# Moving a seventh embedding table from per-row gathers to the one-hot matmul path, with the step schedule adjusted

A Trainium2 kernel in raw Bass, reviewed for correctness before it was run.

## The reference

~~~python
import numpy as np
import jax
import jax.numpy as jnp
def _softmax(x, axis=-1):
    return jax.nn.softmax(x, axis=axis)
def _gelu(x):
    return jax.nn.gelu(x, approximate=True)
def _silu(x):
    return jax.nn.silu(x)
def _sigmoid(x):
    return jax.nn.sigmoid(x)
def _layernorm(x, axis=-1, eps=1e-05):
    m = jnp.mean(x, axis=axis, keepdims=True)
    v = jnp.var(x, axis=axis, keepdims=True)
    return (x - m) / jnp.sqrt(v + eps)
def _scatter_add(tgt, idx, src, axis=0):
    return tgt.at[idx].add(src)
def _segment_sum(src, seg, n):
    return jax.ops.segment_sum(src, seg, n)
kernel_name = 'mk_dlrm_tower_d1_rec_r8_c0b0ef'
def setup_inputs(seed: int=0):
    np.random.seed(seed)
    _w = jnp.asarray
    def _rec_inputs():
        import jax
        import jax.numpy as jnp
        _tk = jax.random.key(seed)
        ids = jnp.stack([jax.random.randint(jax.random.fold_in(_tk, 200 + f), (512,), 0, v, jnp.int32) for f, v in enumerate([1000, 1000, 12500, 1250, 12500, 125000, 1250, 1000, 12500, 12500, 1000, 12500, 12500, 12500, 1250, 1250, 12500, 12500, 1000, 1000, 1000, 1000, 1000, 1000, 1000, 1000])], axis=1)
        tbl_0 = 0.05 * jax.random.normal(jax.random.fold_in(_tk, 500 + 0), (1000, 128), jnp.float32)
        tbl_1 = 0.05 * jax.random.normal(jax.random.fold_in(_tk, 500 + 1), (1000, 128), jnp.float32)
        tbl_2 = 0.05 * jax.random.normal(jax.random.fold_in(_tk, 500 + 2), (12500, 128), jnp.float32)
        tbl_3 = 0.05 * jax.random.normal(jax.random.fold_in(_tk, 500 + 3), (1250, 128), jnp.float32)
        tbl_4 = 0.05 * jax.random.normal(jax.random.fold_in(_tk, 500 + 4), (12500, 128), jnp.float32)
        tbl_5 = 0.05 * jax.random.normal(jax.random.fold_in(_tk, 500 + 5), (125000, 128), jnp.float32)
        tbl_6 = 0.05 * jax.random.normal(jax.random.fold_in(_tk, 500 + 6), (1250, 128), jnp.float32)
        tbl_7 = 0.05 * jax.random.normal(jax.random.fold_in(_tk, 500 + 7), (1000, 128), jnp.float32)
        tbl_8 = 0.05 * jax.random.normal(jax.random.fold_in(_tk, 500 + 8), (12500, 128), jnp.float32)
        tbl_9 = 0.05 * jax.random.normal(jax.random.fold_in(_tk, 500 + 9), (12500, 128), jnp.float32)
        tbl_10 = 0.05 * jax.random.normal(jax.random.fold_in(_tk, 500 + 10), (1000, 128), jnp.float32)
        tbl_11 = 0.05 * jax.random.normal(jax.random.fold_in(_tk, 500 + 11), (12500, 128), jnp.float32)
        tbl_12 = 0.05 * jax.random.normal(jax.random.fold_in(_tk, 500 + 12), (12500, 128), jnp.float32)
        tbl_13 = 0.05 * jax.random.normal(jax.random.fold_in(_tk, 500 + 13), (12500, 128), jnp.float32)
        tbl_14 = 0.05 * jax.random.normal(jax.random.fold_in(_tk, 500 + 14), (1250, 128), jnp.float32)
        tbl_15 = 0.05 * jax.random.normal(jax.random.fold_in(_tk, 500 + 15), (1250, 128), jnp.float32)
        tbl_16 = 0.05 * jax.random.normal(jax.random.fold_in(_tk, 500 + 16), (12500, 128), jnp.float32)
        tbl_17 = 0.05 * jax.random.normal(jax.random.fold_in(_tk, 500 + 17), (12500, 128), jnp.float32)
        tbl_18 = 0.05 * jax.random.normal(jax.random.fold_in(_tk, 500 + 18), (1000, 128), jnp.float32)
        tbl_19 = 0.05 * jax.random.normal(jax.random.fold_in(_tk, 500 + 19), (1000, 128), jnp.float32)
        tbl_20 = 0.05 * jax.random.normal(jax.random.fold_in(_tk, 500 + 20), (1000, 128), jnp.float32)
        tbl_21 = 0.05 * jax.random.normal(jax.random.fold_in(_tk, 500 + 21), (1000, 128), jnp.float32)
        tbl_22 = 0.05 * jax.random.normal(jax.random.fold_in(_tk, 500 + 22), (1000, 128), jnp.float32)
        tbl_23 = 0.05 * jax.random.normal(jax.random.fold_in(_tk, 500 + 23), (1000, 128), jnp.float32)
        tbl_24 = 0.05 * jax.random.normal(jax.random.fold_in(_tk, 500 + 24), (1000, 128), jnp.float32)
        tbl_25 = 0.05 * jax.random.normal(jax.random.fold_in(_tk, 500 + 25), (1000, 128), jnp.float32)
        _rk = jax.random.fold_in(_tk, 7)
        r_dense_proj = -0.000520686 + 1.00062 * jax.random.normal(jax.random.fold_in(_rk, 101), (512, 128), jnp.float32)
        W_top1 = 0.0405887 * jax.random.normal(jax.random.fold_in(_tk, 801), (607, 512), jnp.float32)
        W_top2 = 0.0441942 * jax.random.normal(jax.random.fold_in(_tk, 802), (512, 256), jnp.float32)
        W_top3 = 0.0625 * jax.random.normal(jax.random.fold_in(_tk, 803), (256, 1), jnp.float32)
        b_top1 = jnp.zeros((512,), jnp.float32)
        b_top2 = jnp.zeros((256,), jnp.float32)
        return (r_dense_proj, ids, tbl_0, tbl_1, tbl_2, tbl_3, tbl_4, tbl_5, tbl_6, tbl_7, tbl_8, tbl_9, tbl_10, tbl_11, tbl_12, tbl_13, tbl_14, tbl_15, tbl_16, tbl_17, tbl_18, tbl_19, tbl_20, tbl_21, tbl_22, tbl_23, tbl_24, tbl_25, W_top1, b_top1, W_top2, b_top2, W_top3)
    r_dense_proj, ids, tbl_0, tbl_1, tbl_2, tbl_3, tbl_4, tbl_5, tbl_6, tbl_7, tbl_8, tbl_9, tbl_10, tbl_11, tbl_12, tbl_13, tbl_14, tbl_15, tbl_16, tbl_17, tbl_18, tbl_19, tbl_20, tbl_21, tbl_22, tbl_23, tbl_24, tbl_25, W_top1, b_top1, W_top2, b_top2, W_top3 = _rec_inputs()
    def _L0_rec_setup():
        import jax, jax.numpy as jnp
        import numpy as np
        key = jax.random.key(seed)
        k1, k2 = jax.random.split(key)
        B, N_SPARSE, D = (2048, 26, 128)
        dense_proj = jax.random.normal(k1, (B, D), dtype=jnp.float32)
        sparse_embs = jax.random.normal(k2, (B, N_SPARSE, D), dtype=jnp.float32)
        return {'dense_proj': dense_proj, 'sparse_embs': sparse_embs}
    _L0_rec_all = _L0_rec_setup()
    _L0_rec_in = {k: v for k, v in _L0_rec_all.items() if k in ()}
    del _L0_rec_all
    return {'r_dense_proj': r_dense_proj, 'ids': ids, 'tbl_0': tbl_0, 'tbl_1': tbl_1, 'tbl_2': tbl_2, 'tbl_3': tbl_3, 'tbl_4': tbl_4, 'tbl_5': tbl_5, 'tbl_6': tbl_6, 'tbl_7': tbl_7, 'tbl_8': tbl_8, 'tbl_9': tbl_9, 'tbl_10': tbl_10, 'tbl_11': tbl_11, 'tbl_12': tbl_12, 'tbl_13': tbl_13, 'tbl_14': tbl_14, 'tbl_15': tbl_15, 'tbl_16': tbl_16, 'tbl_17': tbl_17, 'tbl_18': tbl_18, 'tbl_19': tbl_19, 'tbl_20': tbl_20, 'tbl_21': tbl_21, 'tbl_22': tbl_22, 'tbl_23': tbl_23, 'tbl_24': tbl_24, 'tbl_25': tbl_25, 'W_top1': W_top1, 'b_top1': b_top1, 'W_top2': W_top2, 'b_top2': b_top2, 'W_top3': W_top3}
def reference(r_dense_proj, ids, tbl_0, tbl_1, tbl_2, tbl_3, tbl_4, tbl_5, tbl_6, tbl_7, tbl_8, tbl_9, tbl_10, tbl_11, tbl_12, tbl_13, tbl_14, tbl_15, tbl_16, tbl_17, tbl_18, tbl_19, tbl_20, tbl_21, tbl_22, tbl_23, tbl_24, tbl_25, W_top1, b_top1, W_top2, b_top2, W_top3):
    import jax
    import jax.numpy as jnp
    def _L0_rec_ref(dense_proj, sparse_embs):
        import jax, jax.numpy as jnp
        import numpy as np
        all_vecs = jnp.concatenate([dense_proj[:, None, :], sparse_embs], axis=1)
        n = all_vecs.shape[1]
        interactions = jnp.einsum('bnd,bmd->bnm', all_vecs, all_vecs)
        rows, cols = np.triu_indices(n, k=1)
        interact_flat = interactions[:, rows, cols]
        return jnp.concatenate([dense_proj, interact_flat], axis=1)
    e = jnp.stack([tbl_0[ids[:, 0]], tbl_1[ids[:, 1]], tbl_2[ids[:, 2]], tbl_3[ids[:, 3]], tbl_4[ids[:, 4]], tbl_5[ids[:, 5]], tbl_6[ids[:, 6]], tbl_7[ids[:, 7]], tbl_8[ids[:, 8]], tbl_9[ids[:, 9]], tbl_10[ids[:, 10]], tbl_11[ids[:, 11]], tbl_12[ids[:, 12]], tbl_13[ids[:, 13]], tbl_14[ids[:, 14]], tbl_15[ids[:, 15]], tbl_16[ids[:, 16]], tbl_17[ids[:, 17]], tbl_18[ids[:, 18]], tbl_19[ids[:, 19]], tbl_20[ids[:, 20]], tbl_21[ids[:, 21]], tbl_22[ids[:, 22]], tbl_23[ids[:, 23]], tbl_24[ids[:, 24]], tbl_25[ids[:, 25]]], axis=1)
    z = _L0_rec_ref(r_dense_proj, e)
    z = z.reshape(z.shape[0], -1)
    h = jnp.concatenate([z, r_dense_proj], axis=1)
    h = jnp.maximum(h @ W_top1 + b_top1, 0.0)
    h = jnp.maximum(h @ W_top2 + b_top2, 0.0)
    y = h @ W_top3
    return y
_drawn_inputs = setup_inputs
def setup_inputs(seed=0):
    import zlib
    import numpy as np
    out = dict(_drawn_inputs(seed))
    spreads = {'b_top1': (0.0, 0.1), 'b_top2': (0.0, 0.1)}
    factors = {}
    for name, (base, spread) in spreads.items():
        noise = np.random.default_rng([zlib.crc32(name.encode()), seed]).standard_normal(out[name].shape)
        drawn = base * np.exp(spread * noise) if base else spread * noise
        out[name] = jnp.asarray(drawn.astype(out[name].dtype))
    for name, factor in factors.items():
        out[name] = (out[name] * factor).astype(out[name].dtype)
    return out
~~~

## The kernel before

This version passed the check below.

~~~python
import concourse.bass as bass
from concourse import mybir
from contextlib import ExitStack
P = 128
BATCH, D = 512, 128
NTAB = 26
NVEC = NTAB + 1
SLOTS = 32
H1, H2 = 512, 256
HC = H1 // P
TILES = BATCH // P
QUADS = 4
NCOL = NVEC - 1
GROUPS = P // QUADS
GB = 8
NGB = GROUPS // GB
MH = (NCOL + 3) // 4
ONES_ROW = 96
ZT = MH + 1
W1_PIECES = [range(b, min(b + 2, MH)) for b in range(0, MH, 2)] + [range(MH, MH + 2)]
EARLY = 2
WARM = 28
CH = 8
ONEHOT = [(0, 0), (1, 0), (7, 0), (10, 0), (18, 0), (19, 0)]
F32 = mybir.dt.float32
F32R = mybir.dt.float32r
I32 = mybir.dt.int32
ALU = mybir.AluOpType
ACT = mybir.ActivationFunctionType
_HOT = [f for f, _ in ONEHOT]
SLOT_VEC = [0] + [1 + f for f in range(NTAB) if f not in _HOT] + [1 + f for f in reversed(_HOT)]
SLOT_OF = {v - 1: s for s, v in enumerate(SLOT_VEC) if v}
def turns(t):
    n = NVEC - sum(t >= first for _, first in ONEHOT)
    return [range(b, min(b + 4, n)) for b in range(0, n, 4)]
def parts(t):
    return [range(HC)] if t < TILES - 1 else [range(HC // 2), range(HC // 2, HC)]
def program():
    always = [i for i, (_, first) in enumerate(ONEHOT) if first == 0]
    later = [i for i, (_, first) in enumerate(ONEHOT) if first > 0]
    rows = {t: [("rows", t, b) for b in range(len(turns(t)))] for t in range(TILES)}
    hidden = {t: [("hidden", t, q) for q in range(len(parts(t)))] for t in range(TILES)}
    second = {t: [("second", t, q) for q in range(len(parts(t)))] for t in range(TILES)}
    steps = [("split", 0), ("split", 1)]
    for i in always:
        if i == always[-1]:
            steps += rows[0][:EARLY]
            del rows[0][:EARLY]
        steps += [("onehot", i)] + [("split", i + 2)] * (i + 2 in always) + rows[0][:1]
        steps += [("w1_high", i - 2)] * (i >= 2)
        del rows[0][:1]
    last = len(W1_PIECES) - 1
    steps += rows[0] + [("w1_high", p) for p in range(len(always) - 2, last)]
    steps += [("w1_low", p) for p in range(last)]
    for t in range(TILES):
        ahead = rows.get(t + 1, []) + 6 * [None]
        steps += hidden.get(t - 1, []) + [("gram", t, 0), ahead[0], ("gram", t, 1), ahead[1]]
        steps += [("w1_high", last), ("w1_low", last)] * (t == 0)
        steps += [("gram", t, 2)]
        steps += [("gram", t, 3), ahead[2]] + second.get(t - 1, [])
        steps += [("first", t, q) for q in range(len(parts(t)))] + [("split", i) for i in later if t == 0]
        steps += [("relu", t, q) for q in range(len(parts(t)))]
        steps += [ahead[3]] + [("onehot", i) for i in later if t == 0] + ahead[4:]
    return [s for s in steps if s] + hidden[TILES - 1] + second[TILES - 1]
PROGRAM = program()
BANKS = 3
EVENTS = [s for s in PROGRAM if s[0] in ("onehot", "rows", "hidden")]
FIRST_GRAM = EVENTS.index([s for s in PROGRAM[:PROGRAM.index(("gram", 0, 0))] if s in EVENTS][-1]) + 1
EMPTIER = ["act" if n < FIRST_GRAM or n % 2 else "dve" for n in range(len(EVENTS))]
def count(step):
    return [s for s in PROGRAM if s[0] == step[0]].index(step) + 1
def emptied(n):
    return EMPTIER[n], EMPTIER[:n + 1].count(EMPTIER[n])
def low_count(i):
    return (CH + 1) * i + (1 if i else CH + 1)
def fills(t):
    return [n for n, s in enumerate(EVENTS)
            if s[0] == "rows" and s[1] == t or s[0] == "onehot" and ONEHOT[s[1]][1] <= t]
def w1_tiles(p):
    return slice(W1_PIECES[p][0], min(W1_PIECES[p][-1] + 1, ZT))
def pulls(quads):
    return [(j, mq, len(range(mq, NCOL, 4))) for j in quads for mq in range(4)]
def dlrm_tower(nc, dense, ids, hot_ids, hot_tables, tables, w1, w2, b2, w3, out):
    ctx = ExitStack()
    with ctx:
        def sb(name, shape, dtype=F32):
            return ctx.enter_context(nc.sbuf_tensor(name, shape, dtype))
        def pb(name, shape):
            return ctx.enter_context(nc.psum_tensor(name, shape, F32))
        def sem(name):
            return ctx.enter_context(nc.semaphore(name))
        idx = sb("idx", [P, TILES, NTAB], I32)
        ident = sb("ident", [P, P])
        vecs = sb("vecs", [P, 2, len(turns(0)) * 4, D])
        XT = sb("XT", [P, TILES, P, SLOTS])
        Z = sb("Z", [P, MH, P])
        Zh = sb("Zh", [P, ZT, P], F32R)
        Zl = sb("Zl", [P, ZT, P], F32R)
        row_i = sb("row_i", [P, CH], I32)
        row = sb("row", [P, CH])
        hot_id = sb("hot_id", [P, 2, BATCH], I32)
        raw = sb("raw", [P, 2, CH, D])
        high = sb("high", [P, 2, CH, D], F32R)
        low = sb("low", [P, 2, CH, D], F32R)
        hot = sb("hot", [P, CH, BATCH], F32R)
        w1_raw = sb("w1_raw", [P, ZT + 1, H1])
        w1h = sb("w1h", [P, ZT, H1], F32R)
        w1l = sb("w1l", [P, ZT, H1], F32R)
        w2_sb = sb("w2_sb", [P, HC, H2])
        b2_sb = sb("b2_sb", [P, H2])
        w3_sb = sb("w3_sb", [P, H2])
        h1 = sb("h1", [P, H1])
        h1T = sb("h1T", [P, HC, P])
        h2 = sb("h2", [P, H2])
        y = sb("y", [P, TILES])
        turn_ps = [pb(f"turn_ps{i}", [P, 4, P]) for i in range(BANKS)]
        gram_ps = [pb(f"gram_ps{i}", [P, GB, P]) for i in range(2)]
        h1_ps = pb("h1_ps", [P, H1])
        h2_ps = gram_ps[0][:, GB // 2:GB // 2 + H2 // P, :].rearrange("p c u -> p (c u)")
        ids_in = sem("ids_in")
        dense_in = [sem(f"dense_in{t}") for t in range(TILES)]
        hot_id_in = [sem(f"hot_id_in{i}") for i in range(2)]
        raw_in = [sem(f"raw_in{i}") for i in range(2)]
        w1_in = [sem(f"w1_in{p}") for p in range(len(W1_PIECES))]
        w2_in = sem("w2_in")
        rows_in = sem("rows_in")
        gathered = [[sem(f"gathered{t}_{b}") for b in range(len(turns(t)))] for t in range(TILES)]
        ident_set = sem("ident_set")
        pads_set = sem("pads_set")
        row_set = sem("row_set")
        w1_added = sem("w1_added")
        high_set = sem("high_set")
        w1_high = sem("w1_high")
        w1_low = sem("w1_low")
        z_high = sem("z_high")
        z_low = sem("z_low")
        hot_used = sem("hot_used")
        hot_set = sem("hot_set")
        turned = sem("turned")
        taken = {"act": sem("taken_act"), "dve": sem("taken_dve")}
        grams = sem("grams")
        pulled_dve = sem("pulled_dve")
        pulled_act = sem("pulled_act")
        h1_summed = sem("h1_summed")
        h1_ready = sem("h1_ready")
        h2_summed = sem("h2_summed")
        h2_biased = sem("h2_biased")
        y_ready = sem("y_ready")
        y_stored = sem("y_stored")
        block = ctx.enter_context(nc.Block())
        @block.sync
        def _(sp):
            def load_hot_id(i):
                if i >= 2:
                    sp.wait_ge(hot_set, (CH + 1) * (i - 1))
                sp.dma_start(hot_id[:, i % 2, :], hot_ids[i, :].partition_broadcast(P)).then_inc(hot_id_in[i % 2], 16)
            def load_raw(i):
                if i >= 2:
                    sp.wait_ge(hot_set, low_count(i - 2))
                sp.dma_start(raw[:, i % 2, :, :], hot_tables[i]).then_inc(raw_in[i % 2], 16)
            def load_dense(t):
                if t >= 2:
                    sp.wait_ge(turned, EVENTS.index(("rows", t - 2, 0)) + 1)
                sp.dma_start(vecs[:, t % 2, 0, :], dense[t * P:(t + 1) * P, :]).then_inc(dense_in[t], 16)
            sp.dma_start(idx[:], ids).then_inc(ids_in, 16)
            load_hot_id(0)
            load_raw(1)
            load_hot_id(1)
            load_dense(0)
            load_dense(1)
            def load_w1(p):
                at = slice(W1_PIECES[p][0], W1_PIECES[p][-1] + 1)
                sp.dma_start(w1_raw[:, at, :], w1[:, at, :]).then_inc(w1_in[p], 16)
            for i in range(2, len(ONEHOT)):
                load_raw(i)
                if i - 2 < len(W1_PIECES):
                    load_w1(i - 2)
                load_hot_id(i)
            for p in range(len(ONEHOT) - 2, len(W1_PIECES)):
                load_w1(p)
            sp.dma_start(w2_sb[:], w2).then_inc(w2_in, 16)
            sp.dma_start(b2_sb[:], b2.partition_broadcast(P)).then_inc(rows_in, 16)
            sp.dma_start(w3_sb[:], w3.partition_broadcast(P)).then_inc(rows_in, 16)
            for t in range(2, TILES):
                load_dense(t)
            for t in range(TILES):
                sp.wait_ge(y_ready, t + 1)
                sp.dma_start(out[t * P:(t + 1) * P, :], y[:, t:t + 1]).then_inc(y_stored, 16)
            sp.wait_ge(y_stored, 16 * TILES)
        @block.gpsimd
        def _(pool):
            pool.iota(row_i[:], pattern=[[1, CH]], base=0, channel_multiplier=CH).then_inc(row_set, 1)
            pool.memset(ident[:], 0.0).then_inc(ident_set, 1)
            pool.wait_ge(ident_set, 1)
            pool.affine_select(out=ident[:], in_=ident[:], compare_op=ALU.not_equal, fill=1.0,
                               base=0, pattern=[[-1, P]], channel_multiplier=1).then_inc(ident_set, 1)
            pool.wait_ge(ids_in, 16)
            for t in range(TILES):
                for b, slots in enumerate(turns(t)):
                    if t >= 2:
                        pool.wait_ge(turned, EVENTS.index(("rows", t - 2, b)) + 1)
                    for slot in slots:
                        if slot >= 1:
                            f = SLOT_VEC[slot] - 1
                            pool.indirect_dma_start(
                                vecs[:, t % 2, slot, :], None, tables[f],
                                bass.IndirectOffsetOnAxis(ap=idx[:, t, f:f + 1], axis=0),
                            ).then_inc(gathered[t][b], 16)
        def empty(eng, name, copy, n):
            if EMPTIER[n] != name:
                return
            kind, bank = EVENTS[n][0], turn_ps[n % BANKS]
            eng.wait_ge(turned, n + 1)
            if kind == "onehot":
                table, first = ONEHOT[EVENTS[n][1]]
                ins = copy(XT[:, first:, :, SLOT_OF[table]],
                           bank[:, first:, :])
            elif kind == "rows":
                t, b = EVENTS[n][1:]
                slots = turns(t)[b]
                ins = copy(XT[:, t, :, slots[0]:slots[-1] + 1],
                           bank[:, 0:len(slots), :].rearrange("p f b -> p b f"))
            else:
                chunks = parts(EVENTS[n][1])[EVENTS[n][2]]
                ins = copy(h1T[:, chunks[0]:chunks[-1] + 1, :], bank[:, 0:len(chunks), :])
            ins.then_inc(taken[name], 1)
        def pull(eng, copy, quads, t, k, done):
            eng.wait_ge(grams, NGB * t + k + 1)
            for j, mq, n in pulls(quads):
                last = copy(
                    Z[32 * mq:32 * mq + 32, 0:n, 4 * GB * k + j:4 * GB * (k + 1):4].rearrange("p m g -> p g m"),
                    gram_ps[k % 2][32 * j:32 * j + 32, :, NCOL * j + mq:NCOL * (j + 1):4])
            last.then_inc(done, 1)
        def layer1(t, q):
            chunks = parts(t)[q]
            n = P * len(chunks)
            bank = h1_ps[:] if q == 0 else gram_ps[0][:, 0:HC, :].rearrange("p c u -> p (c u)")
            return bank[:, 0:n], slice(P * chunks[0], P * chunks[0] + n)
        def samples(k):
            return slice(4 * GB * k, 4 * GB * (k + 1))
        @block.vector
        def _(dve):
            copy = nc.vector.tensor_copy
            dve.memset(XT[:, :, :, NVEC:SLOTS], 0.0).then_inc(pads_set, 1)
            dve.memset(Z[64:128, MH - 1, :], 0.0).then_inc(pads_set, 1)
            dve.wait_ge(pads_set, 2)
            dve.memset(Z[ONES_ROW:ONES_ROW + 1, MH - 1, :], 1.0).then_inc(pads_set, 1)
            dve.wait_ge(row_set, 1)
            copy(row[:], row_i[:]).then_inc(row_set, 1)
            dve.wait_ge(row_set, 2)
            def split(i):
                slot, first = i % 2, ONEHOT[i][1]
                def low_part():
                    dve.wait_ge(high_set, i + 1)
                    dve.tensor_tensor(low[:, slot], raw[:, slot], high[:, slot].bitcast(F32),
                                      ALU.subtract).then_inc(hot_set, 1)
                if i >= 1:
                    low_part()
                dve.wait_ge(hot_id_in[slot], 16 * (i // 2 + 1))
                for c in range(CH):
                    if i >= 1 and c < CH - 1:
                        dve.wait_ge(hot_used, (CH - 1) * (i - 1) + c + 1)
                    elif i >= 1:
                        dve.wait_ge(turned, EVENTS.index(("onehot", i - 1)) + 1)
                    dve.tensor_scalar(hot[:, c, first * P:], hot_id[:, slot, first * P:], row[:, c:c + 1], None,
                                      ALU.is_equal).then_inc(hot_set, 1)
                if i == 0:
                    low_part()
            def w1_add():
                dve.wait_ge(w1_in[-1], 16)
                dve.tensor_tensor(w1_raw[:, MH, :], w1_raw[:, MH, :], w1_raw[:, MH + 1, :],
                                  ALU.add).then_inc(w1_added, 1)
            def w1_piece(p):
                at = w1_tiles(p)
                dve.wait_ge(w1_high, p + 1)
                dve.tensor_tensor(w1l[:, at, :], w1_raw[:, at, :], w1h[:, at, :].bitcast(F32),
                                  ALU.subtract).then_inc(w1_low, 1)
            def lows(t, k):
                dve.wait_ge(z_high, NGB * t + k + 1)
                if k == 0:
                    dve.tensor_tensor(Zl[:, MH, :], XT[:, t, :, 0], Zh[:, MH, :].bitcast(F32), ALU.subtract)
                at = samples(k)
                dve.tensor_tensor(Zl[:, 0:MH, at], Z[:, :, at], Zh[:, 0:MH, at].bitcast(F32),
                                  ALU.subtract).then_inc(z_low, 1)
            def last_layer(t):
                dve.wait_ge(h2_summed, t + 1)
                dve.tensor_tensor(h2[:], h2_ps, b2_sb[:], ALU.add).then_inc(h2_biased, 1)
                dve.wait_ge(h2_biased, t + 1)
                nc.vector.scalar_tensor_tensor(h2[:], h2[:], 0.0, w3_sb[:], ALU.max, ALU.mult,
                                               accum_out=y[:, t:t + 1]).then_inc(y_ready, 1)
            for step in PROGRAM:
                kind, at = step[0], step[1:]
                if kind == "split":
                    split(*at)
                if kind == "gram":
                    pull(dve, copy, (0, 1), *at, pulled_dve)
                if kind == "gram":
                    if at[1] >= 1:
                        lows(at[0], at[1] - 1)
                    if at[1] == NGB - 1:
                        lows(*at)
                if step == ("gram", 0, 0):
                    dve.wait_ge(rows_in, 32)
                if step == ("w1_high", len(W1_PIECES) - 1):
                    w1_add()
                if kind == "w1_low":
                    w1_piece(*at)
                if step in EVENTS:
                    empty(dve, "dve", copy, EVENTS.index(step))
                if kind == "second" and at[1] == len(parts(at[0])) - 1:
                    last_layer(at[0])
        @block.scalar
        def _(act):
            def copy(o, i):
                return nc.scalar.activation(o, i, ACT.Copy)
            act.dma_start(raw[:, 0, :, :], hot_tables[0]).then_inc(raw_in[0], 16)
            for step in PROGRAM:
                kind, at = step[0], step[1:]
                if kind == "split":
                    i = at[0]
                    act.wait_ge(raw_in[i % 2], 16 * (i // 2 + 1))
                    if i >= 2:
                        act.wait_ge(turned, EVENTS.index(("onehot", i - 2)) + 1)
                    copy(high[:, i % 2], raw[:, i % 2]).then_inc(high_set, 1)
                if step == ("gram", 0, 0):
                    act.wait_ge(pads_set, 3)
                if kind == "gram":
                    t, k = at
                    pull(act, copy, (2, 3), t, k, pulled_act)
                    if k == 0:
                        copy(Zh[:, MH, :], XT[:, t, :, 0])
                    act.wait_ge(pulled_act, NGB * t + k + 1)
                    act.wait_ge(pulled_dve, NGB * t + k + 1)
                    copy(Zh[:, 0:MH, samples(k)], Z[:, :, samples(k)]).then_inc(z_high, 1)
                if kind == "w1_high":
                    tiles = w1_tiles(*at)
                    if at[0] == len(W1_PIECES) - 1:
                        act.wait_ge(w1_added, 1)
                    else:
                        act.wait_ge(w1_in[at[0]], 16)
                    copy(w1h[:, tiles, :], w1_raw[:, tiles, :]).then_inc(w1_high, 1)
                if kind == "relu":
                    act.wait_ge(h1_summed, count(("first", *at)))
                    ps, units = layer1(*at)
                    nc.scalar.activation(h1[:, units], ps, ACT.Relu).then_inc(h1_ready, 1)
                if step in EVENTS:
                    empty(act, "act", copy, EVENTS.index(step))
        @block.tensor
        def _(pe):
            def taken_out(n):
                name, count = emptied(n)
                pe.wait_ge(taken[name], count)
            def event(step):
                n = EVENTS.index(step)
                if n >= BANKS:
                    taken_out(n - BANKS)
                return turn_ps[n % BANKS]
            def onehot(i):
                bank, slot, first = event(("onehot", i)), i % 2, ONEHOT[i][1]
                if i == 0:
                    pe.wait_ge(high_set, 1)
                order = [(c, part) for c in range(CH) for part in (high, low)]
                if i == 0:
                    order.sort(key=lambda step: step[1] is low)
                for n, (c, part) in enumerate(order):
                    if part is high:
                        pe.wait_ge(hot_set, (CH + 1) * i + c + (2 if i else 1))
                    elif i == c == 0:
                        pe.wait_ge(hot_set, low_count(0))
                    mm = nc.tensor.matmul(bank[:, first:, :].rearrange("p t b -> p (t b)"),
                                          part[:, slot, c, :], hot[:, c, first * P:],
                                          start=n == 0, stop=n == len(order) - 1)
                    if part is low:
                        mm.then_inc(hot_used if c < CH - 1 else turned, 1)
            def rows(t, b):
                bank, slots = event(("rows", t, b)), turns(t)[b]
                if b == 0:
                    pe.wait_ge(dense_in[t], 16)
                pe.wait_ge(gathered[t][b], 16 * len([s for s in slots if s >= 1]))
                for i, slot in enumerate(slots):
                    mm = nc.tensor.transpose(bank[:, i, :], vecs[:, t % 2, slot, :], ident[:])
                mm.then_inc(turned, 1)
            def gram(t, k):
                if k == 0:
                    for name in taken:
                        counts = [emptied(n)[1] for n in fills(t) if EMPTIER[n] == name]
                        if counts:
                            pe.wait_ge(taken[name], max(counts))
                if t == k == 0:
                    pe.wait_ge(pads_set, 3)
                if NGB * t + k >= 2:
                    pe.wait_ge(pulled_dve, NGB * t + k - 1)
                    pe.wait_ge(pulled_act, NGB * t + k - 1)
                if k == 0 and t >= 2:
                    pe.wait_ge(h2_biased, t - 1)
                for g in range(GB):
                    s = QUADS * (GB * k + g)
                    mm = nc.tensor.matmul(gram_ps[k % 2][:, g, 0:QUADS * NCOL],
                                          XT[:, t, s:s + QUADS, :].rearrange("p b s -> p (b s)"),
                                          XT[:, t, s:s + QUADS, 1:NVEC], start=True, stop=True)
                mm.then_inc(grams, 1)
            def first(t, q):
                ps, units = layer1(t, q)
                if t >= 1 and q == 0:
                    pe.wait_ge(h1_ready, count(("relu", t, 0)) - 1)
                if t == 0:
                    pe.wait_ge(w1_low, len(W1_PIECES))
                pe.wait_ge(z_low, NGB * t + 1)
                nc.tensor.matmul(ps, Zh[:, MH, :], w1h[:, MH, units], start=True, stop=False)
                nc.tensor.matmul(ps, Zh[:, MH, :], w1l[:, MH, units], start=False, stop=False)
                nc.tensor.matmul(ps, Zl[:, MH, :], w1h[:, MH, units], start=False, stop=False)
                pe.wait_ge(z_high, NGB * (t + 1))
                for mh in range(MH):
                    nc.tensor.matmul(ps, Zh[:, mh, :], w1h[:, mh, units], start=False, stop=False)
                    nc.tensor.matmul(ps, Zh[:, mh, :], w1l[:, mh, units], start=False, stop=False)
                pe.wait_ge(z_low, NGB * (t + 1))
                for mh in range(MH):
                    mm = nc.tensor.matmul(ps, Zl[:, mh, :], w1h[:, mh, units], start=False, stop=mh == MH - 1)
                mm.then_inc(h1_summed, 1)
            def hidden(t, q):
                bank = event(("hidden", t, q))
                pe.wait_ge(h1_ready, count(("relu", t, q)))
                for i, c in enumerate(parts(t)[q]):
                    mm = nc.tensor.transpose(bank[:, i, :], h1[:, c * P:(c + 1) * P], ident[:])
                mm.then_inc(turned, 1)
            def second(t, q):
                if t == 0:
                    pe.wait_ge(w2_in, 16)
                if q == 0:
                    batch = NGB * min(t + 1, TILES - 1) + NGB - 2
                    pe.wait_ge(pulled_dve, batch + 1)
                    pe.wait_ge(pulled_act, batch + 1)
                    if t >= 1:
                        pe.wait_ge(h2_biased, t)
                taken_out(EVENTS.index(("hidden", t, q)))
                for c in parts(t)[q]:
                    mm = nc.tensor.matmul(h2_ps, h1T[:, c, :], w2_sb[:, c, :], start=c == 0, stop=c == HC - 1)
                if c == HC - 1:
                    mm.then_inc(h2_summed, 1)
            pe.wait_ge(ident_set, 2)
            for _ in range(WARM):
                nc.tensor.transpose(gram_ps[0][:, 0, :], ident[:], ident[:])
            work = {"onehot": onehot, "rows": rows, "gram": gram, "first": first, "hidden": hidden, "second": second}
            for step in PROGRAM:
                if step[0] in work:
                    work[step[0]](*step[1:])
def w1_rows():
    import numpy as np
    pairs = NVEC * (NVEC - 1) // 2
    bias, zero = D + pairs + D, D + pairs + D + 1
    rows = np.full((P, ZT + 1), zero)
    for n in range(NVEC):
        for m in range(n + 1, NVEC):
            mh, mq = divmod(m - 1, 4)
            a, b = sorted((SLOT_VEC[n], SLOT_VEC[m]))
            rows[32 * mq + n, mh] = D + a * (2 * NVEC - a - 1) // 2 + b - a - 1
    rows[ONES_ROW, MH - 1] = bias
    rows[:, MH] = np.arange(D)
    rows[:, MH + 1] = D + pairs + np.arange(D)
    return rows
def kernel(**inputs):
    import numpy as np
    import concourse.bacc as bacc
    from concourse.bass_utils import run_bass_kernel_spmd as run
    inputs = {k: np.asarray(v) for k, v in inputs.items()}
    w1 = np.concatenate([inputs["W_top1"], inputs["b_top1"][None, :], np.zeros((1, H1), np.float32)])[w1_rows()]
    hot = np.stack([np.pad(inputs[f"tbl_{f}"], ((0, P * CH - inputs[f"tbl_{f}"].shape[0]), (0, 0))) for f, _ in ONEHOT])
    arrays = {
        "dense": inputs["r_dense_proj"],
        "ids": inputs["ids"].reshape(TILES, P, NTAB).transpose(1, 0, 2),
        "hot_ids": inputs["ids"][:, [f for f, _ in ONEHOT]].T,
        "hot_tables": hot.reshape(len(ONEHOT), P, CH, D),
        "w1": w1,
        "w2": inputs["W_top2"].reshape(HC, P, H2).transpose(1, 0, 2),
        "b2": inputs["b_top2"],
        "w3": inputs["W_top3"][:, 0],
    }
    arrays |= {f"tbl_{f}": inputs[f"tbl_{f}"] for f in range(NTAB)}
    arrays = {k: np.ascontiguousarray(v) for k, v in arrays.items()}
    nc = bacc.Bacc("TRN2", target_bir_lowering=False, num_devices=1)
    ap = {k: nc.dram_tensor(k, v.shape, mybir.dt.from_np(v.dtype), kind="ExternalInput").ap()
          for k, v in arrays.items()}
    out = nc.dram_tensor("y_out", (BATCH, 1), F32, kind="ExternalOutput").ap()
    dlrm_tower(nc, ap["dense"], ap["ids"], ap["hot_ids"], ap["hot_tables"], [ap[f"tbl_{f}"] for f in range(NTAB)],
               ap["w1"], ap["w2"], ap["b2"], ap["w3"], out)
    return run(nc, [arrays], core_ids=[0]).results[0]["y_out"]
def pe_count(s):
    return {'onehot':lambda i:2*CH,'rows':lambda t,b:len(turns(t)[b]),'gram':lambda t,k:GB,'first':lambda t,q:3*ZT,'hidden':lambda t,q:len(parts(t)[q]),'second':lambda t,q:len(parts(t)[q])}[s[0]](*s[1:]) if s[0] in ('onehot','rows','gram','first','hidden','second') else 0
~~~

## The change

Table 20 joins the small tables whose rows are looked up by a one-hot matmul, so each batch tile gathers 19 rows per sample instead of 20. The 20 remaining vectors, dense included, fill five transposing turns of four slots, and the one-slot sixth turn disappears. The schedule generator is adjusted so that the longer one-hot loop issues each first-layer weight piece once and leaves the summed last piece in its later place. The vector engine also waits explicitly for its own weight addition before it computes the low part of that piece.

~~~diff
--- before.py
+++ after.py
@@ -20,9 +20,9 @@
 W1_PIECES = [range(b, min(b + 2, MH)) for b in range(0, MH, 2)] + [range(MH, MH + 2)]
 EARLY = 2
 WARM = 28
 CH = 8
-ONEHOT = [(0, 0), (1, 0), (7, 0), (10, 0), (18, 0), (19, 0)]
+ONEHOT = [(0, 0), (1, 0), (7, 0), (10, 0), (18, 0), (19, 0), (20, 0)]
 F32 = mybir.dt.float32
 F32R = mybir.dt.float32r
 I32 = mybir.dt.int32
 ALU = mybir.AluOpType
@@ -38,19 +38,19 @@
 def program():
     always = [i for i, (_, first) in enumerate(ONEHOT) if first == 0]
     later = [i for i, (_, first) in enumerate(ONEHOT) if first > 0]
     rows = {t: [("rows", t, b) for b in range(len(turns(t)))] for t in range(TILES)}
+    last = len(W1_PIECES) - 1
     hidden = {t: [("hidden", t, q) for q in range(len(parts(t)))] for t in range(TILES)}
     second = {t: [("second", t, q) for q in range(len(parts(t)))] for t in range(TILES)}
     steps = [("split", 0), ("split", 1)]
     for i in always:
         if i == always[-1]:
             steps += rows[0][:EARLY]
             del rows[0][:EARLY]
         steps += [("onehot", i)] + [("split", i + 2)] * (i + 2 in always) + rows[0][:1]
-        steps += [("w1_high", i - 2)] * (i >= 2)
+        steps += [("w1_high", i - 2)] * (2 <= i < last + 2)
         del rows[0][:1]
-    last = len(W1_PIECES) - 1
     steps += rows[0] + [("w1_high", p) for p in range(len(always) - 2, last)]
     steps += [("w1_low", p) for p in range(last)]
     for t in range(TILES):
         ahead = rows.get(t + 1, []) + 6 * [None]
@@ -271,8 +271,10 @@
                 dve.tensor_tensor(w1_raw[:, MH, :], w1_raw[:, MH, :], w1_raw[:, MH + 1, :],
                                   ALU.add).then_inc(w1_added, 1)
             def w1_piece(p):
                 at = w1_tiles(p)
+                if p == len(W1_PIECES) - 1:
+                    dve.wait_ge(w1_added, 1)
                 dve.wait_ge(w1_high, p + 1)
                 dve.tensor_tensor(w1l[:, at, :], w1_raw[:, at, :], w1h[:, at, :].bitcast(F32),
                                   ALU.subtract).then_inc(w1_low, 1)
             def lows(t, k):
~~~

## The check

The check is the build for the chip, then a run in the instruction-level simulator with its race detector on. The run must end, and the outputs must be finite and agree with the reference within bounds. The ways it can end:

A. it passes
B. a data race: two accesses to the same memory (SBUF, PSUM or DRAM) that nothing orders, a PSUM bank conflict among them
C. a semaphore race: a wait that different increments can meet, or an increment or clear that is not ordered with a wait and can change what the wait sees
D. deadlock or hang: instructions wait on each other for ever, whether the build finds the cycle, the simulator stops, or the run times out
E. NaN or inf turns up in an output or on the way
F. wrong values: finite, but they differ from the reference by more than the check allows
G. a read of memory that was never written or still holds another tile's data, or an access out of bounds
H. the build refuses the kernel: no space, an operand or instruction that the hardware rules do not allow, or a check of the builder such as low-precision accumulation
I. the chip stops the program with an error

## The review, before the run

**Schedule.** `MH`=7, `W1_PIECES` has 5 entries and `last`=4. The condition `(2 <= i < last + 2)` emits `w1_high` 0..3 at i=2..5 and nothing at i=6. Without it, piece 4 would be emitted twice and `w1_high` would be counted wrong. `range(len(always) - 2, last)` is `range(5, 4)`, which is empty. Piece 4 appears once, in t=0. `w1_high` and `w1_low` both end at 5, which `first` needs.

**Loads.** SP runs i=2..6 and issues `load_w1(0..4)`, and the trailing loop is empty. `load_raw(6)` waits for `low_count(4)`=37, the low part of split 4. `load_hot_id(6)` waits for 45, the end of split 4. Split 6 waits for `raw_in[0]`≥64 (loads 0, 2, 4, 6) and `hot_id_in[0]`≥64. Each reload follows a consumer that waited for the previous load, so no wait can be met by the wrong DMA.

**One-hot buffers.** ACT rewrites `high` slot 0 for i=6 after `turned`≥9, the end of onehot 4. `low` is written after `high_set`≥7, which carries that order. `hot[:, c]` waits for `hot_used`≥7·5+c+1, and its last chunk waits for `turned`≥11. PE waits for `hot_set` up to 63, and seven splits produce 63.

**Events.** Twelve still precede the first gram: seven one-hots and five row turns. `FIRST_GRAM` stays 12. Then rows1 are 12–16, hidden0 17, rows2 18–22, hidden1 23, rows3 24–28, hidden2 29 and hidden3 30 and 31. `turned` totals 32.

**Changed emptiers (least trusted).** Hidden0, 1 and 2 are now all emptied by ACT, hidden3_0 by DVE and hidden3_1 by ACT.
- PE event n waits for `emptied(n-3)`: 17 needs 14 (DVE), 20 needs 17 (ACT), 30 needs 27 (ACT), 31 needs 28 (DVE). Each emptying stands earlier in the common program order, so no cycle forms.
- `h1T` is rewritten only after `turned` for the new hidden step. In PE order that follows `second` of the previous tile, which waited for the previous emptying.
- `h2` is rewritten by `last_layer(3)` on DVE after `last_layer(2)` used it. The DVE emptying of event 30 follows `last_layer(2)`, PE's `second(3, 0)` waits for it, and `h2_summed` returns the order to DVE.

**Gram inputs.** `fills(0)` gives ACT count 12 and no DVE count, which `if counts` handles. `fills(1)` gives ACT 14 and DVE 3, which includes event 16. The ACT and DVE reads of `XT[:, t, :, 0]` follow `grams` and `z_high`.

**Gathers.** `vecs` now has 20 slots and the turns use 0..19. Waits are 48 for b=0 and 64 otherwise, matching 3 and 4 gathers. Reuse at t≥2 waits for the matching `rows` transpose.

**Weight sum.** `dve.wait_ge(w1_added, 1)` waits for an increment issued earlier on DVE, so it cannot block. ACT also waits for it before `w1_high` reaches 5. The new wait only makes explicit an order that already held.

**PSUM.** The eight banks are laid out as before: three turn banks, two double-bank gram buffers and one `h1_ps`. `h2_ps` and `layer1(3, 1)` remain in separate banks of `gram_ps[0]`, and their waits are unchanged.

**Values and space.**
- Table 20 has 1000 rows, padded to 1024; `row` covers p·8+c.
- `SLOT_VEC` puts hot tables in slots 20..26, and `w1_rows` derives its permutation from the same list.
- Slots 0..26 of `XT` are all written, and the pads 27..31 are zeroed.
- SBUF use is about 206,300 bytes per partition, below the 208 KiB that the Trainium skill's SBUF page gives as usable and about 4 KiB less than before.
- The high-plus-low float32r lookup is the one already used for six tables of the same size, so the error should stay at that level.

No suspicion remains open. The residue is a detector subtlety from the shifted parity or a slightly larger rounding error.

A 94%, B 2%, C 1%, D 1%, E 0.3%, F 0.7%, G 0.4%, H 0.5%, I 0.1%

Forecast: A.

## The result

The version passed the check.

## An earlier try

An earlier version of this change failed with a data race:

~~~text
RaceCondition: Single-core race (core 0)
READ(w1_raw) without proper synchronization with prior op WRITE(w1_raw) which is DVE instruction #92, but this READ is only synchronized with DVE instructions through #80.
Prior Instruction I-515 : DVE TensorTensor wait:S[w1_in4]>=16 out=[dt.float32@w1_raw_set+3584:[[4608, 128], [1, 512]]] in=[dt.float32@w1_raw_set+3584:[[4608, 128], [1, 512]], dt.float32@w1_raw_set+4096:[[4608, 128], [1, 512]]] op=AluOpType.add  update:S[w1_added]++1
Current Instruction I-517 : DVE TensorTensor wait:S[w1_high]>=5 out=[dt.float32r@w1l_set+3584:[[4096, 128], [1, 512]]] in=[dt.float32@w1_raw_set+3584:[[4608, 128], [1, 512]], dt.float32@w1h_set+3584:[[4096, 128], [1, 512]]] op=AluOpType.subtract  update:S[w1_low]++1
~~~

From that version to this one:

~~~diff
--- before.py
+++ after.py
@@ -39,6 +39,7 @@
     always = [i for i, (_, first) in enumerate(ONEHOT) if first == 0]
     later = [i for i, (_, first) in enumerate(ONEHOT) if first > 0]
     rows = {t: [("rows", t, b) for b in range(len(turns(t)))] for t in range(TILES)}
+    last = len(W1_PIECES) - 1
     hidden = {t: [("hidden", t, q) for q in range(len(parts(t)))] for t in range(TILES)}
     second = {t: [("second", t, q) for q in range(len(parts(t)))] for t in range(TILES)}
     steps = [("split", 0), ("split", 1)]
@@ -47,9 +48,8 @@
             steps += rows[0][:EARLY]
             del rows[0][:EARLY]
         steps += [("onehot", i)] + [("split", i + 2)] * (i + 2 in always) + rows[0][:1]
-        steps += [("w1_high", i - 2)] * (i >= 2)
+        steps += [("w1_high", i - 2)] * (2 <= i < last + 2)
         del rows[0][:1]
-    last = len(W1_PIECES) - 1
     steps += rows[0] + [("w1_high", p) for p in range(len(always) - 2, last)]
     steps += [("w1_low", p) for p in range(last)]
     for t in range(TILES):
@@ -272,6 +272,8 @@
                                   ALU.add).then_inc(w1_added, 1)
             def w1_piece(p):
                 at = w1_tiles(p)
+                if p == len(W1_PIECES) - 1:
+                    dve.wait_ge(w1_added, 1)
                 dve.wait_ge(w1_high, p + 1)
                 dve.tensor_tensor(w1l[:, at, :], w1_raw[:, at, :], w1h[:, at, :].bitcast(F32),
                                   ALU.subtract).then_inc(w1_low, 1)
~~~

## Which parts matter

Each of these was run through the same check:

- the change without its part at lines 24 to 24 (from `ONEHOT = [(0, 0), (1, 0), (7, 0), (10, 0), (18, 0), (19, 0)]`) of the kernel before: passed the check
- the change without its part at lines 275 to 275 (from `dve.wait_ge(w1_high, p + 1)`) of the kernel before: passed the check

## Why

**Step list.** The earlier try decides this. It kept `[("w1_high", i - 2)] * (i >= 2)`, so with seven one-hot tables i=6 emitted `("w1_high", 4)`, and the t=0 body emitted it again. The vector engine runs `w1_add()` whenever `step == ("w1_high", len(W1_PIECES) - 1)`, so the add ran twice.

The report fits a count of that version's vector instructions:
- Three memsets, one copy and seven splits of nine make 67.
- The first add is #68, and low pieces 0 to 3 are #69–72.
- The eight pulls of gram (0, 0) are #73–80, and event 12 is #81.
- The pulls of gram (0, 1) are #82–89, and `lows(0, 0)` is #90–91.
- The second add is #92, the write in the report.

The scalar engine's first copy of piece 4 had already taken `w1_high` to 5. So `dve.wait_ge(w1_high, p + 1)`, which is ≥5 for p=4, could pass without the second add. The newest order the vector engine held came from `z_high`≥1 in `lows`, whose copy had waited for the pulls ending at #80. Program order on one engine did not count as synchronisation.

**What restores the order.** `(2 <= i < last + 2)` stops at piece 3, and `range(len(always) - 2, last)` is `range(5, 4)`. Piece 4 now occurs once. The chain is add, `act.wait_ge(w1_added, 1)`, scalar copy, fifth `w1_high`, subtract. `first` still gets its five `w1_low` increments.

**The new wait.** Leaving out the part at line 275 passed, so `dve.wait_ge(w1_added, 1)` is not needed once the step is unique. By the code, that wait alone would not repair the earlier try, because the first add already raises `w1_added` to 1 (not run). The second add would also put the second weight slice in twice, giving wrong values. The detector stopped before outputs were compared, so that too is not run.

**Schedule edits with six tables.** Leaving out the part at line 24 passed. There i ends at 5, `last + 2` is 6, and the new condition excludes nothing.

**Slot reuse for the seventh table.** `load_raw(6)` waits for `hot_set`≥37, the low part of split 4. `load_hot_id(6)` waits for 45, the end of split 4. The scalar copy into `high` slot 0 waits for `turned`≥9, since onehot 4 is event 8. The last `hot` chunk waits for `turned`≥11, since onehot 5 is event 10. PE waits up to `hot_set`≥63, the total of seven splits. For the reloads of `raw` and `hot_id` and for the last `hot` chunk, a waiting index one table too early could overwrite data still being read (not run). The wait before `high` repeats one the scalar engine already made when it emptied event 8.

**Events and emptiers.** Seven one-hots and five row turns again make 12 events before the first gram, so `FIRST_GRAM` is unchanged. Later events shift, and hidden steps land on 17, 23, 29, 30 and 31. `emptied(n)` computes engine and count from the same list, so the waits follow the shift. A literal engine name there would have gone stale.

**Layout.** `SLOT_VEC`, `SLOT_OF` and `w1_rows` share `ONEHOT`, so weight rows and vector slots permute together.

**Not settled.** The runs show no error margin, and no run restores the old step condition while keeping the new wait.

## On a chip

No run on a chip is shown, so the float32r rounding of the high-plus-low products and real engine timing remain open. The gram pulls keep the vector engine on quadrants 0 and 1 and the scalar engine on 2 and 3 of a shared bank, a pairing the Trainium skill's PSUM page reports as clean on trn2.

## The review in hindsight

The forecast was right, and the deciding step was the schedule paragraph: it enumerated i=2..6, found the second copy of piece 4 that the old condition would emit, and checked that `range(5, 4)` adds nothing. The review's statement that the new wait "only makes explicit an order that already held" is confirmed by the run without that part.

One thing was left short. "`w1_high` would be counted wrong" names the symptom without following it. The extra step also fires `w1_add()` a second time, and the early fifth increment lets the subtract pass its wait while that add is unordered. Following the `step ==` test in the vector loop would have shown both the data race and the slice added twice, and so why the condition, rather than the added wait, carries the correctness.

## What to carry to other kernels

When a list that drives a generated schedule grows, enumerate the steps again and check that each one-time step occurs exactly once: a duplicate repeats its side effects and can meet a cumulative semaphore wait too early. A write and a later read of the same bytes on the same Vector engine need a semaphore path or an explicit drain between them even in program order; the race detector refused such a pair here, and the Trainium skill's Vector engine page reports stale reads on trn2 where two consecutive instructions form such a pair without a semaphore. After a race fix that touches two places, run it without each one, since here the added wait proved redundant.
